# A change to a kernel

A Trainium2 kernel in Tile for eight cores. Each change is traced through the code before it is run; then its result is given, and at the end why.

## The inputs

From the reference program:

~~~python
kernel_name = 'mk_seq_preln_d1_jaxref_r8_0c5eb3'
~~~

The reference program's inputs, by name, type and shape, before any split over the cores:

~~~text
L0_attn_x: bfloat16 [32, 256, 128]
L0_attn_Wq: bfloat16 [128, 128]
L0_attn_Wk: bfloat16 [128, 128]
L0_attn_Wv: bfloat16 [128, 128]
L0_attn_Wo: bfloat16 [128, 128]
L0_ffn_gate_kernel: bfloat16 [128, 16]
L0_ffn_gate_bias: bfloat16 [16]
L0_ffn_w_gate: bfloat16 [16, 128, 64]
L0_ffn_w_up: bfloat16 [16, 128, 64]
L0_ffn_w_down: bfloat16 [16, 64, 128]
L0_ffn_sw_gate: bfloat16 [128, 128]
L0_ffn_sw_up: bfloat16 [128, 128]
L0_ffn_sw_down: bfloat16 [128, 128]
~~~

## The kernel

This version passes the check below.

~~~python
import ml_dtypes
import numpy as np
import concourse.bass as bass
import concourse.tile as tile
from concourse import mybir
from concourse.libnrt import PhysicalAddress, get_dma_mask_from_physical, logical_to_physical_core_id
from concourse.kernels.custom_comms.operand import DstId, remote_transfer
BF = mybir.dt.bfloat16
FH = mybir.dt.float16
F32 = mybir.dt.float32
ALU = mybir.AluOpType
ACTF = mybir.ActivationFunctionType
AX = mybir.AxisListType
DVE_HEADS = 5
ENG = mybir.EngineType
CORES = ("core_a", "core_b", "hbm")
def input_shard_spec():
    return {"L0_attn_x": (CORES, None, None)}
def _tables():
    ident = np.eye(128, dtype=np.float32)
    p = np.arange(128)[:, None] % 64
    up = (np.arange(128)[:, None] >= 64)
    i = np.arange(64)[None, :]
    own = (i >= p).astype(np.float32)
    nxt = (p > i).astype(np.float32)
    m0 = np.concatenate([np.where(up, nxt, own), np.where(up, own, nxt)], 1)
    m1 = np.concatenate([np.where(up, 0.0, own), np.where(up, own, nxt)], 1)
    heads = (((np.arange(128)[:, None] // 8) % 4) == np.arange(4)[None, :]).astype(np.float32)
    tie = np.broadcast_to(np.arange(16) * -1.2e-7, (128, 16)).astype(np.float32)
    return (np.concatenate([ident, m0, m1], 1).astype(ml_dtypes.bfloat16), ident.astype(np.float16),
            np.concatenate([heads, tie], 1).astype(np.float32))
def kernel(tc, ins, outs):
    nc = tc.nc
    out = outs[0]
    x = ins["L0_attn_x"]
    tb_b, tb_h, tb_f = _tables()
    table_b = nc.inline_tensor(tb_b, "table_b")
    table_h = nc.inline_tensor(tb_h, "table_h")
    table_f = nc.inline_tensor(tb_f, "table_f")
    comb_dram = nc.dram_tensor("comb_dram", [2, 16, 512], BF)
    from contextlib import ExitStack
    with ExitStack() as es:
        const = es.enter_context(tc.sbuf_pool(name="const", bufs=1))
        work = es.enter_context(tc.sbuf_pool(name="work", bufs=2))
        big = es.enter_context(tc.psum_pool(name="big", bufs=2))
        acc = es.enter_context(tc.psum_pool(name="acc", bufs=1))
        tr = acc
        nc.scalar.preload_act_table_set("natural_log_exp_and_others")
        xs = const.tile([128, 8, 128], BF, name="xs")
        xv = x[:, :, :].rearrange("b (p k) c -> p b k c", k=2)
        xb = xs[:].rearrange("p (b k) c -> p b k c", k=2)
        wn = const.tile([128, 4, 128], BF, name="wn")
        cb_t = const.tile([128, 384], BF, name="cb_t")
        idh = const.tile([128, 128], FH, name="idh")
        cf = const.tile([128, 20], F32, name="cf")
        W = {nm: ins["L0_attn_W" + nm][:, :] for nm in "qkvo"}
        nc.sync.dma_start(out=xb[:, 0], in_=xv[:, 0])
        nc.scalar.dma_start(out=cb_t[:], in_=table_b[:, :])
        nc.gpsimd.dma_start(out=idh[:], in_=table_h[:, :])
        nc.sync.dma_start(out=wn[:, 0, :], in_=W["q"])
        nc.scalar.dma_start(out=wn[:, 1, :], in_=W["k"])
        nc.gpsimd.dma_start(out=xb[:, 2], in_=xv[:, 2])
        nc.sync.dma_start(out=xb[:, 1], in_=xv[:, 1])
        nc.scalar.dma_start(out=wn[:, 2, :], in_=W["v"])
        nc.gpsimd.dma_start(out=xb[:, 3], in_=xv[:, 3])
        nc.sync.dma_start(out=cf[:], in_=table_f[:, :])
        nc.sync.dma_start(out=wn[:, 3, :], in_=W["o"])
        gk = const.tile([128, 16], BF, name="gk")
        nc.sync.dma_start(out=gk[:], in_=ins["L0_ffn_gate_kernel"][:, :])
        gb = const.tile([128, 16], BF, name="gb")
        nc.sync.dma_start(out=gb[:], in_=ins["L0_ffn_gate_bias"][:].partition_broadcast(128))
        wg = const.tile([128, 9, 128], BF, name="wg")
        wu = const.tile([128, 9, 128], BF, name="wu")
        wd = const.tile([128, 9, 128], BF, name="wd")
        for w, a, bnm in ((wg, "w_gate", "sw_gate"), (wu, "w_up", "sw_up")):
            nc.sync.dma_start(out=w[:, 0:8, :].rearrange("p a (e m) -> p (a e) m", e=2),
                              in_=ins["L0_ffn_" + a][:, :, :].rearrange("e h m -> h e m"))
            nc.sync.dma_start(out=w[:, 8, :], in_=ins["L0_ffn_" + bnm][:, :])
        nc.sync.dma_start(out=wd[:, 0:8, :], in_=ins["L0_ffn_w_down"][:, :, :].flatten_outer_dims().rearrange("(a p) h -> p a h", p=128))
        nc.sync.dma_start(out=wd[:, 8, :], in_=ins["L0_ffn_sw_down"][:, :])
        idb = cb_t[:, 0:128]
        msk = cb_t[:, 128:384].rearrange("p (k f) -> p k f", k=2)
        vz = const.tile([128, 4, 2, 16, 9], FH, name="vz")
        vf = const.tile([128, 8, 16, 9], FH, name="vf")
        zero = const.tile([128, 512], BF, name="zero")
        bias = const.tile([128, 16], F32, name="bias")
        kc = const.tile([128, 4], F32, name="kc")
        nc.vector.memset(kc[:, 0:2], 1e-5)
        nc.vector.memset(kc[:, 2:4], -0.5)
        nc.vector.memset(vf[:, :, :, 8], 1.0)
        nc.vector.memset(zero[:], 0.0)
        nc.gpsimd.memset(vz[0:64, :, 1], 0.0)
        nc.gpsimd.memset(vz[64:128, :, 0], 0.0)
        xn = const.tile([128, 8, 128], FH, name="xn")
        xnT = const.tile([128, 1024], FH, name="xnT")
        kT = const.tile([128, 1024], FH, name="kT")
        qT = const.tile([128, 1024], FH, name="qT")
        qm = const.tile([128, 4, 1024], FH, name="qm")
        wt = const.tile([128, 4, 128], BF, name="wt")
        x1 = const.tile([128, 8, 128], F32, name="x1")
        xn2T = const.tile([128, 8, 128], FH, name="xn2T")
        lg = const.tile([128, 8, 16], F32, name="lg")
        mine = const.tile([128, 8, 128], BF, name="mine")
        every = [const.tile([128, 8, 512], BF, name="every%d" % k) for k in range(2)]
        scale = float(1.0 / np.sqrt(8.0))
        st_, mv_, rs_ = {}, {}, {}
        def ln_stats(key, src):
            st = work.tile([128, 2, 6], F32, name="st", bufs=3)
            mv = work.tile([128, 2, 2], F32, name="mv", bufs=3)
            for k in range(2):
                nc.vector.bn_stats(out=st[:, k, :], in_=src[:, k, :])
                nc.vector.bn_aggr(out=mv[:, k, :], in_=st[:, k, :])
            mv_[key] = mv
        def ln_rstd(key, pool=False):
            rs = work.tile([128, 2], F32, name="rs", bufs=3)
            mv = mv_[key]
            if pool:
                nc.gpsimd.tensor_tensor(out=rs[:], in0=mv[:, :, 1], in1=kc[:, 0:2], op=ALU.add)
                nc.gpsimd.tensor_tensor(out=rs[:], in0=rs[:], in1=kc[:, 2:4], op=ALU.pow)
            else:
                nc.scalar.activation(out=rs[:], in_=mv[:, :, 1], func=ACTF.Ln, bias=kc[:, 0:1])
                nc.scalar.activation(out=rs[:], in_=rs[:], func=ACTF.Exp, scale=-0.5)
            rs_[key] = rs
        def ln_apply(key, src, dst, eng):
            for k in range(2):
                eng.tensor_scalar(out=dst[:, k, :], in0=src[:, k, :], scalar1=mv_[key][:, k, 0:1], scalar2=rs_[key][:, k:k + 1],
                                  op0=ALU.subtract, op1=ALU.mult)
        def xsb(b):
            return xs[:, 2 * b:2 * b + 2, :]
        def warm(n, dst):
            for _ in range(n):
                nc.tensor.matmul(dst, lhsT=zero[:, 0:128], rhs=zero[:, 0:dst.free_size()], start=False, stop=False, skip_group_check=True)
        hold = {}
        def p_stats(b):
            ln_stats(("a", b), xsb(b))
        def p_rstd(b):
            ln_rstd(("a", b))
        def p_apply(b):
            ln_apply(("a", b), xsb(b), xn[:, 2 * b:2 * b + 2, :], nc.vector)
        def p_tr(b):
            xp = tr.tile([128, 2, 128], FH, name="xp", tag="pre")
            for k in range(2):
                nc.tensor.transpose(xp[:, k, :], xn[:, 2 * b + k, :], idh[:])
            hold["xp", b] = xp
        def p_xnT(b):
            sl = slice(256 * b, 256 * b + 256)
            nc.vector.tensor_copy(out=xnT[:, sl].rearrange("c (p k) -> c p k", k=2), in_=hold["xp", b][:].rearrange("c k p -> c p k"))
        def p_qk(b):
            sl = slice(256 * b, 256 * b + 256)
            qk = acc.tile([128, 2, 256], F32, name="qk", tag="pre")
            for k in range(2):
                nc.tensor.matmul(qk[:, k, :], lhsT=wt[:, k, :], rhs=xnT[:, sl], start=True, stop=True)
            hold["qk", b] = qk
        def p_v(b):
            vp = tr.tile([128, 2, 16, 8], F32, name="vp", tag="ffn" if b < 2 else "pre")
            for k in range(2):
                t = 2 * b + k
                nc.tensor.matmul(vp[:, k].rearrange("p h d -> p (h d)"), lhsT=xnT[:, 128 * t:128 * t + 128], rhs=wt[:, 2, :], start=True, stop=True)
            hold["vp", b] = vp
        def p_qT(b):
            nc.scalar.copy(out=qT[:, 256 * b:256 * b + 256], in_=hold["qk", b][:, 0, :])
        def p_kT(b, eng):
            eng(out=kT[:, 256 * b:256 * b + 256], in_=hold["qk", b][:, 1, :])
        def p_vf(b):
            nc.scalar.copy(out=vf[:, 2 * b:2 * b + 2, :, 0:8].rearrange("p t h d -> p (t h) d"), in_=hold["vp", b][:].rearrange("p t h d -> p (t h) d"))
            nc.gpsimd.tensor_copy(out=vz[0:64, b, 0], in_=vf[0:64, 2 * b])
            nc.gpsimd.tensor_copy(out=vz[64:128, b, 1], in_=vf[64:128, 2 * b])
        def p_qm(b):
            sl = slice(256 * b, 256 * b + 256)
            for j in range(4):
                nc.vector.tensor_scalar(out=qm[:, j, sl], in0=qT[:, sl], scalar1=cf[:, j:j + 1], scalar2=None, op0=ALU.mult)
        o_, pt_, s_ = {}, {}, {}
        def score(u):
            t, rr = u // 2, u % 2
            hf = t % 2
            s = big.tile([128, 2, 4, 128], F32, name="s", tag="big")
            s_[u] = s
            with tc.high_priority():
                for r2 in range(2):
                    r = 2 * rr + r2
                    rows = slice(32 * r, 32 * r + 32)
                    nc.tensor.matmul(s[0:64, r2, :, :], lhsT=kT[rows, 128 * t:128 * t + 64],
                                     rhs=qm[rows, :, 128 * t:128 * t + 128], start=True, stop=True, tile_position=(32 * r, 0))
                    lo = 128 * t + (128 if hf == 0 else 64)
                    base = qm[rows, :, lo:lo + 64]
                    rhs = bass.AP(base.tensor, base.offset, [base.ap[0], base.ap[1], [-64 if hf == 0 else 0, 2], base.ap[2]])
                    nc.tensor.matmul(s[64:128, r2, :, :].rearrange("p j (k i) -> p j k i", k=2), lhsT=kT[rows, 128 * t + 64:128 * t + 128],
                                     rhs=rhs, start=True, stop=True, tile_position=(32 * r, 64))
        def expo(u):
            pt = work.tile([128, 8, 128], BF, name="pt", bufs=4)
            pt_[u] = pt
            e = nc.scalar.activation(out=pt[:], in_=s_[u][:].rearrange("p r j c -> p (r j) c"), func=ACTF.Exp, scale=scale)
            if u >= 14:
                hold.setdefault("exps", []).append(e)
        def mask(u):
            pt = pt_[u]
            mk = msk[:, (u // 2) % 2, :].unsqueeze(1)
            for eng, a, n in ((nc.vector, 0, DVE_HEADS), (nc.gpsimd, DVE_HEADS, 8 - DVE_HEADS)):
                if n:
                    eng.tensor_tensor(out=pt[:, a:a + n, :], in0=pt[:, a:a + n, :], in1=mk.to_broadcast([128, n, 128]), op=ALU.mult)
        def values(u):
            t, rr = u // 2, u % 2
            b, hf = t // 2, t % 2
            if u % 4 == 0:
                o = acc.tile([128, 2, 16, 9], F32, name="o", tag="o")
                o_[b] = o
                nc.tensor.matmul(o[:].rearrange("p t h d -> p (t h d)"), lhsT=zero[:, 0:128], rhs=zero[:, 0:288], start=True, stop=False, skip_group_check=True)
            o, pt = o_[b], pt_[u]
            for k in range(8):
                h = 8 * rr + k
                if hf == 0:
                    nc.tensor.matmul(o[0:64, :, h, :], lhsT=pt[:, k, 0:64], rhs=vz[:, b, :, h, :], start=False, stop=False, skip_group_check=True)
                    nc.tensor.matmul(o[64:128, 0, h, :], lhsT=pt[:, k, 64:128], rhs=vf[:, t, h, :], start=False, stop=True, skip_group_check=True)
                else:
                    nc.tensor.matmul(o[:, 1, h, :], lhsT=pt[:, k, :], rhs=vf[:, t, h, :], start=False, stop=True, skip_group_check=True)
        def f_norm(b):
            o = o_[b]
            rl = work.tile([128, 2, 16], F32, name="rl")
            nc.vector.reciprocal(out=rl[:], in_=o[:, :, :, 8])
            on = work.tile([128, 2, 16, 8], FH, name="on")
            nc.vector.tensor_tensor(out=on[:].rearrange("p t h d -> p (t h) d"), in0=o[:, :, :, 0:8].rearrange("p t h d -> p (t h) d"),
                                    in1=rl[:].rearrange("p t h -> p (t h)").unsqueeze(2).to_broadcast([128, 32, 8]), op=ALU.mult)
            hold["on", b] = on
        def f_otr(b):
            on = hold["on", b]
            op = tr.tile([128, 2, 128], FH, name="op", tag="wo")
            for k in range(2):
                nc.tensor.transpose(op[:, k, :], on[:, k].rearrange("p h d -> p (h d)"), idh[:])
            hold["op", b] = op
        def f_oT(b):
            oT = work.tile([128, 2, 128], FH, name="oT")
            nc.scalar.copy(out=oT[:], in_=hold["op", b][:])
            hold["oT", b] = oT
        def f_wo(b):
            ap = tr.tile([128, 2, 128], F32, name="ap", tag="wo")
            od = hold["oT", b][:].rearrange("c t p -> c (t p)").rearrange("c (p k) -> c k p", k=2)
            for k in range(2):
                nc.tensor.matmul(ap[:, k, :], lhsT=od[:, k, :], rhs=wt[:, 3, :], start=True, stop=True)
            hold["ap", b] = ap
        def f_x1(b):
            xb1 = x1[:, 2 * b:2 * b + 2, :]
            nc.vector.tensor_tensor(out=xb1, in0=hold["ap", b][:], in1=xsb(b), op=ALU.add)
            ln_stats(("f", b), xb1)
        def f_rstd(b):
            ln_rstd(("f", b), pool=(b >= 2))
        def f_apply(b):
            xn2 = work.tile([128, 2, 128], FH, name="xn2")
            ln_apply(("f", b), x1[:, 2 * b:2 * b + 2, :], xn2, nc.vector)
            hold["xn2", b] = xn2
        def f_tr(b):
            xp2 = tr.tile([128, 2, 128], FH, name="xp2", tag="ffn")
            for k in range(2):
                nc.tensor.transpose(xp2[:, k, :], hold["xn2", b][:, k, :], idh[:])
            hold["xp2", b] = xp2
        def f_xT(b):
            nc.vector.tensor_copy(out=xn2T[:, 2 * b:2 * b + 2, :], in_=hold["xp2", b][:])
        def f_lg(b):
            lp = tr.tile([128, 2, 16], F32, name="lp", tag="ffn")
            for k in range(2):
                nc.tensor.matmul(lp[:, k, :], lhsT=xn2T[:, 2 * b + k, :], rhs=gk[:], start=True, stop=True)
            hold["lp", b] = lp
        def f_sig(b):
            lb = lg[:, 2 * b:2 * b + 2, :]
            if b >= 2:
                nc.scalar.activation(out=lb, in_=hold["lp", b][:], func=ACTF.Tanh, scale=0.5)
            else:
                e = nc.scalar.activation(out=lb, in_=hold["lp", b][:], func=ACTF.Exp, scale=-1.0)
                hold.setdefault("exps", []).append(e)
        def f_sg2(b):
            lb = lg[:, 2 * b:2 * b + 2, :]
            if b >= 2:
                nc.vector.tensor_scalar(out=lb, in0=lb, scalar1=0.5, scalar2=0.5, op0=ALU.mult, op1=ALU.add)
            else:
                nc.vector.tensor_scalar(out=lb, in0=lb, scalar1=1.0, scalar2=None, op0=ALU.add)
                nc.vector.reciprocal(out=lb, in_=lb)
        cbs = {}
        def router(hb):
            T = 4
            e = lg[:, 4 * hb:4 * hb + 4, :]
            sc = work.tile([128, T, 16], F32, name="sc")
            nc.vector.tensor_tensor(out=sc[:], in0=e, in1=bias[:].unsqueeze(1).to_broadcast([128, T, 16]), op=ALU.add)
            yield
            s2 = sc[:].rearrange("p t (g k) -> p (t g) k", k=2)
            hi = work.tile([128, T * 8], F32, name="hi")
            ps = work.tile([128, T * 8], F32, name="ps")
            nc.vector.tensor_tensor(out=hi[:], in0=s2[:, :, 0], in1=s2[:, :, 1], op=ALU.max)
            yield
            nc.vector.tensor_tensor(out=ps[:], in0=s2[:, :, 0], in1=s2[:, :, 1], op=ALU.add)
            yield
            h2 = hi[:].rearrange("p (g k) -> p g k", k=2)
            p2 = ps[:].rearrange("p (g k) -> p g k", k=2)
            gs = work.tile([128, T * 4], F32, name="gs")
            nc.vector.tensor_tensor(out=gs[:], in0=h2[:, :, 0], in1=h2[:, :, 1], op=ALU.add)
            yield
            nc.vector.tensor_tensor(out=gs[:], in0=gs[:], in1=p2[:, :, 0], op=ALU.max)
            yield
            nc.vector.tensor_tensor(out=gs[:], in0=gs[:], in1=p2[:, :, 1], op=ALU.max)
            yield
            g2 = gs[:].rearrange("p (g k) -> p g k", k=2)
            gh = work.tile([128, T * 2], F32, name="gh")
            gl = work.tile([128, T * 2], F32, name="gl")
            nc.vector.tensor_tensor(out=gh[:], in0=g2[:, :, 0], in1=g2[:, :, 1], op=ALU.max)
            yield
            nc.vector.tensor_tensor(out=gl[:], in0=g2[:, :, 0], in1=g2[:, :, 1], op=ALU.min)
            yield
            gh2 = gh[:].rearrange("p (g k) -> p g k", k=2)
            gl2 = gl[:].rearrange("p (g k) -> p g k", k=2)
            ta = work.tile([128, T], F32, name="ta")
            tb = work.tile([128, T], F32, name="tb")
            nc.vector.tensor_tensor(out=ta[:], in0=gh2[:, :, 0], in1=gh2[:, :, 1], op=ALU.min)
            yield
            nc.vector.tensor_tensor(out=tb[:], in0=gl2[:, :, 0], in1=gl2[:, :, 1], op=ALU.max)
            yield
            nc.vector.tensor_tensor(out=ta[:], in0=ta[:], in1=tb[:], op=ALU.max)
            yield
            gm = work.tile([128, T, 4], F32, name="gm")
            nc.vector.tensor_tensor(out=gm[:], in0=gs[:].rearrange("p (t g) -> p t g", g=4),
                                    in1=ta[:].unsqueeze(2).to_broadcast([128, T, 4]), op=ALU.is_ge)
            yield
            mk = work.tile([128, T, 16], F32, name="mk")
            nc.vector.tensor_tensor(out=mk[:].rearrange("p t (g k) -> p (t g) k", k=4), in0=sc[:].rearrange("p t (g k) -> p (t g) k", k=4),
                                    in1=gm[:].rearrange("p t g -> p (t g)").unsqueeze(2).to_broadcast([128, T * 4, 4]), op=ALU.mult)
            yield
            t8 = work.tile([128, T, 8], F32, name="t8")
            for t in range(T):
                nc.vector.max(out=t8[:, t, :], in_=mk[:, t, :])
            yield
            sm = work.tile([128, T], F32, name="sm")
            nc.vector.tensor_reduce(out=sm[:], in_=t8[:, :, 0:4], axis=AX.X, op=ALU.add)
            yield
            nc.vector.tensor_scalar(out=sm[:], in0=sm[:], scalar1=1e-20, scalar2=None, op0=ALU.add)
            yield
            nc.vector.reciprocal(out=sm[:], in_=sm[:])
            yield
            ge = work.tile([128, T, 16], F32, name="ge")
            nc.vector.tensor_tensor(out=ge[:], in0=mk[:], in1=t8[:, :, 3:4].to_broadcast([128, T, 16]), op=ALU.is_ge)
            yield
            nc.vector.scalar_tensor_tensor(out=ge[:], in0=ge[:], scalar=2.5, in1=mk[:], op0=ALU.mult, op1=ALU.mult)
            yield
            cw = work.tile([128, 16, T], BF, name="cw")
            nc.vector.tensor_tensor(out=cw[:].rearrange("p e t -> p t e"), in0=ge[:], in1=sm[:].unsqueeze(2).to_broadcast([128, T, 16]), op=ALU.mult)
            yield
            cp = acc.tile([64, 128], BF, name="cp", tag="ffn")
            nc.tensor.transpose(cp[:], cw[:].rearrange("p e t -> p (e t)"), idb)
            cT = work.tile([64, 128], BF, name="cT")
            nc.vector.tensor_copy(out=cT[:], in_=cp[:])
            yield
            nc.sync.dma_start(out=comb_dram[hb].rearrange("e (t p) -> (e t) p", p=128), in_=cT[:])
            cb = const.tile([128, 8, 512], BF, name="cb%d" % hb)
            v = comb_dram[hb].rearrange("(a e) n -> e a n", e=2)
            for a0 in (0, 4):
                for sd in range(2):
                    nc.sync.dma_start(out=cb[64 * sd:64 * sd + 64, a0:a0 + 4, :], in_=v[sd, a0:a0 + 4].unsqueeze(0).to_broadcast([64, 4, 512]))
            cbs[hb] = cb
        gu_, hh_, y_ = {}, {}, {}
        def gate_up(hb, a):
            rhs = xn2T[:, 4 * hb:4 * hb + 4, :].rearrange("p t c -> p (t c)")
            gu = big.tile([128, 2, 512], F32, name="gu", tag="big")
            nc.tensor.matmul(gu[:, 0, :], lhsT=wg[:, a, :], rhs=rhs, start=True, stop=True)
            nc.tensor.matmul(gu[:, 1, :], lhsT=wu[:, a, :], rhs=rhs, start=True, stop=True)
            gu_[hb, a] = gu
        def hidden(hb, a):
            gu = gu_[hb, a]
            sg = work.tile([128, 512], BF, name="sg", bufs=6)
            act = nc.scalar.activation(out=sg[:], in_=gu[:, 0, :], func=ACTF.Silu)
            for other in hold["exps"]:
                tc.add_manual_dep(act.ins, other.ins.name, mybir.DependencyInfo(mybir.DependencyClass.NoSync, mybir.DependencyReason.DATA))
            hh = work.tile([128, 512], BF, name="hh", bufs=10)
            if hb == 0 or a in (1, 3, 5, 6):
                ub = work.tile([128, 512], BF, name="ub", bufs=6)
                nc.scalar.copy(out=ub[:], in_=gu[:, 1, :])
                eng = nc.gpsimd if hb == 0 and a in (3, 0, 2, 5, 4) else nc.vector
                eng.tensor_tensor(out=hh[:], in0=ub[:], in1=sg[:], op=ALU.mult)
            else:
                nc.vector.tensor_tensor(out=hh[:], in0=gu[:, 1, :], in1=sg[:], op=ALU.mult)
            hh_[hb, a] = hh
        def combine(hb, a):
            hh = hh_[hb, a]
            if a < 8:
                eng = nc.gpsimd if a in ((), (0, 5))[hb] else nc.vector
                eng.tensor_tensor(out=hh[:], in0=hh[:], in1=cbs[hb][:, a, :], op=ALU.mult)
        def down(hb, a, first, last):
            if first:
                y = acc.tile([128, 4, 128], F32, name="y", tag=("o", "pre")[hb])
                y_[hb] = y
                nc.tensor.matmul(y[:].rearrange("p t c -> p (t c)"), lhsT=zero[:, 0:128], rhs=zero[:], start=True, stop=False, skip_group_check=True)
            y, hh = y_[hb], hh_[hb, a]
            for t in range(4):
                nc.tensor.matmul(y[:, t, :], lhsT=hh[:, 128 * t:128 * t + 128], rhs=wd[:, a, :], start=False, stop=last, skip_group_check=True)
            if last:
                nc.vector.tensor_tensor(out=mine[:, 4 * hb:4 * hb + 4, :], in0=y[:], in1=x1[:, 4 * hb:4 * hb + 4, :], op=ALU.add)
        cc = es.enter_context(tc.collective(replica_groups=[list(range(8))], shared_outs=[every[0][:], every[1][:]], sems=14))
        ov = out[:, :, :].rearrange("(r h b) (p k) c -> h p r b (k c)", r=8, h=2, k=2)
        def send(hb):
            src = mine[:, 4 * hb:4 * hb + 4, :]
            flat = src.rearrange("p t c -> p (t c)")
            for arm in tc.SwitchCoreId([ENG.Pool, ENG.SP]):
                rank = arm.logical % 8
                root = logical_to_physical_core_id(arm.logical - rank, arm.node_id_4, trn_type="TRN2")
                if rank:
                    pa = PhysicalAddress.from_phys(root)
                    cc.remote_dma_fused([remote_transfer(dst_ids=[DstId(rid=pa.rid, pnc=pa.pnc)],
                                                         dma_engine_mask=get_dma_mask_from_physical(arm.pa.phys, root),
                                                         remote_sem=cc.sems[7 * hb + rank - 1].sem, src=flat, dst=every[hb][:, rank, :])])
                else:
                    cc.wait_entry_barrier(synchronizes=[])
                    nc.sync.dma_start(out=ov[hb, :, 0], in_=src.rearrange("p (b k) c -> p b (k c)", k=2))
                    for r in range(1, 8):
                        peer = logical_to_physical_core_id(arm.logical + r, arm.node_id_4, trn_type="TRN2")
                        got = every[hb][:, r, :]
                        cc.wait_inc(cc.sems[7 * hb + r - 1], bin(get_dma_mask_from_physical(peer, arm.pa.phys)).count("1"), acquire=[got])
                        nc.sync.dma_start(out=ov[hb, :, r], in_=got.rearrange("p (b f) -> p b f", b=2))
        with tc.manual_schedule(engines={ENG.PE, ENG.SP}):
            idle = acc.tile([128, 512], F32, name="idle", tag="o")
            nc.tensor.matmul(idle[:], lhsT=zero[:, 0:128], rhs=zero[:], start=True, stop=True, skip_group_check=True)
            warm(4, idle[:])
            wtp = tr.tile([128, 4, 128], BF, name="wtp", tag="wo")
            for k in range(3):
                nc.tensor.transpose(wtp[:, k, :], wn[:, k, :], idb)
            warm(1, idle[:])
            p_stats(0)
            p_rstd(0)
            nc.scalar.copy(out=wt[:, 0:3, :], in_=wtp[:, 0:3, :])
            p_apply(0)
            p_tr(0)
            warm(3, idle[:])
            p_xnT(0)
            p_qk(0)
            p_v(0)
            warm(4, idle[:])
            p_qT(0)
            p_kT(0, nc.vector.tensor_copy)
            p_qm(0)
            score(0)
            score(1)
            expo(0)
            p_stats(1)
            p_rstd(1)
            p_apply(1)
            p_tr(1)
            warm(1, idle[:])
            p_xnT(1)
            p_qk(1)
            p_vf(0)
            p_qT(1)
            p_kT(1, nc.scalar.copy)
            mask(0)
            p_qm(1)
            p_v(1)
            expo(1)
            nc.tensor.transpose(wtp[:, 3, :], wn[:, 3, :], idb)
            p_vf(1)
            nc.scalar.copy(out=wt[:, 3, :], in_=wtp[:, 3, :])
            warm(2, idle[:])
            mask(1)
            nc.gpsimd.tensor_add(out=bias[:], in0=cf[:, 4:20], in1=gb[:])
        with tc.manual_schedule(engines={ENG.SP}):
            act, dve, pe = {}, {}, {}
            def at(d, step, f, *a):
                d.setdefault(step, []).append((f, a))
            for b in (2, 3):
                z = 4 * (b - 2)
                at(dve, z, p_stats, b)
                at(act, z + 1, p_rstd, b)
                at(dve, z + 2, p_apply, b)
                at(pe, z + 2, p_tr, b)
                at(dve, z + 3, p_xnT, b)
                at(pe, z + 3, p_qk, b)
                at(pe, z + 3, p_v, b)
                at(act, z + 4, p_qT, b)
                at(act, z + 4, p_kT, b, nc.scalar.copy)
                at(act, z + 4, p_vf, b)
                at(dve, z + 5, p_qm, b)
            for b in range(4):
                z = 4 * b
                for d, k, f in ((dve, 5, f_norm), (pe, 5, f_otr), (act, 6, f_oT), (pe, 6, f_wo), (dve, 7, f_x1), (act, 8, f_rstd),
                                (dve, 8, f_apply), (pe, 8, f_tr), (dve, 9, f_xT), (pe, 9, f_lg), (act, 10, f_sig), (dve, 10, f_sg2)):
                    at(d, z + k, f, b)
            def run(d, step):
                for f, a in d.get(step, []):
                    f(*a)
            order = (8, 1, 3, 0, 2, 5, 4, 6, 7)
            moe = [(hb, a) for hb in range(2) for a in order]
            LAG = 5
            gi = [0]
            chains = []
            def drain(n):
                for _ in range(n):
                    if chains:
                        try:
                            next(chains[0])
                        except StopIteration:
                            chains.pop(0)
            def gate_next():
                if gi[0] < len(moe):
                    gate_up(*moe[gi[0]])
                    gi[0] += 1
            for u in range(16):
                if u > 1:
                    expo(u)
                if u + 2 < 16:
                    score(u + 2)
                run(act, u)
                run(dve, u)
                if u >= 14:
                    gate_next()
                if u > 1:
                    mask(u)
                if u > 0:
                    values(u - 1)
                run(pe, u)
            values(15)
            for u in range(16, 25):
                run(act, u)
                run(dve, u)
                run(pe, u)
            for hb in range(2):
                for _ in router(hb):
                    pass
            for i in range(len(moe) + LAG):
                if i < len(moe):
                    hidden(*moe[i])
                    gate_next()
                if i >= LAG:
                    hb, a = moe[i - LAG]
                    combine(hb, a)
                    down(hb, a, a == order[0], a == order[-1])
                    if a == order[-1]:
                        send(hb)
~~~

## The check

Each version is built for the chip and then run in the instruction-level simulator with its race detector on. The run must end, and the outputs must be finite and agree with the reference within bounds. A version can fail by a data race, a semaphore race, a deadlock, NaN or inf, wrong values, a read of memory that it has not written, or a refusal by the build. The simulator fills memory that was never written with NaN and refuses most reads of bytes that still belong to an earlier tile. Tile gives a tile its slot at its first write; tiles of one tag take their slots in the order in which the code first writes them, while other ready work may be reordered; a deadlock over slots is found when the kernel is built. The race detector takes semaphore waits and drains, with what follows from them, as order. Queue order serves between TensorE's matmuls and transposes, except in the row-tile case below; on another engine it does not order a compute instruction's write after an earlier compute instruction's read, whatever the distance. It also counts as data races, when nothing orders them, two engines on one PSUM bank and 32-partition quadrant, reads included; two matmuls from different row tiles of one tiling mode into one bank and quadrant; and two Pool instructions in which different Q7 cores both read or both write the same 16 partitions, the cores being counted from each operand's start partition. A wait on an engine's compute instruction covers its earlier compute instructions. Most reads of SBUF or PSUM bytes last written under another tensor's name are refused, padding included.

## Change 1, to the kernel above

~~~diff
--- before.py
+++ after.py
@@ -152,7 +152,7 @@
                 nc.tensor.matmul(qk[:, k, :], lhsT=wt[:, k, :], rhs=xnT[:, sl], start=True, stop=True)
             hold["qk", b] = qk
         def p_v(b):
-            vp = tr.tile([128, 2, 16, 8], F32, name="vp", tag="ffn" if b < 2 else "pre")
+            vp = tr.tile([128, 2, 16, 8], F32, name="vp", tag="post" if b < 2 else "pre")
             for k in range(2):
                 t = 2 * b + k
                 nc.tensor.matmul(vp[:, k].rearrange("p h d -> p (h d)"), lhsT=xnT[:, 128 * t:128 * t + 128], rhs=wt[:, 2, :], start=True, stop=True)
@@ -202,7 +202,7 @@
             t, rr = u // 2, u % 2
             b, hf = t // 2, t % 2
             if u % 4 == 0:
-                o = acc.tile([128, 2, 16, 9], F32, name="o", tag="o")
+                o = acc.tile([128, 2, 16, 9], F32, name="o", tag="o", bufs=2)
                 o_[b] = o
                 nc.tensor.matmul(o[:].rearrange("p t h d -> p (t h d)"), lhsT=zero[:, 0:128], rhs=zero[:, 0:288], start=True, stop=False, skip_group_check=True)
             o, pt = o_[b], pt_[u]
@@ -223,7 +223,7 @@
             hold["on", b] = on
         def f_otr(b):
             on = hold["on", b]
-            op = tr.tile([128, 2, 128], FH, name="op", tag="wo")
+            op = tr.tile([128, 2, 128], FH, name="op", tag="post")
             for k in range(2):
                 nc.tensor.transpose(op[:, k, :], on[:, k].rearrange("p h d -> p (h d)"), idh[:])
             hold["op", b] = op
@@ -232,7 +232,7 @@
             nc.scalar.copy(out=oT[:], in_=hold["op", b][:])
             hold["oT", b] = oT
         def f_wo(b):
-            ap = tr.tile([128, 2, 128], F32, name="ap", tag="wo")
+            ap = tr.tile([128, 2, 128], F32, name="ap", tag="post")
             od = hold["oT", b][:].rearrange("c t p -> c (t p)").rearrange("c (p k) -> c k p", k=2)
             for k in range(2):
                 nc.tensor.matmul(ap[:, k, :], lhsT=od[:, k, :], rhs=wt[:, 3, :], start=True, stop=True)
@@ -248,14 +248,14 @@
             ln_apply(("f", b), x1[:, 2 * b:2 * b + 2, :], xn2, nc.vector)
             hold["xn2", b] = xn2
         def f_tr(b):
-            xp2 = tr.tile([128, 2, 128], FH, name="xp2", tag="ffn")
+            xp2 = tr.tile([128, 2, 128], FH, name="xp2", tag="post")
             for k in range(2):
                 nc.tensor.transpose(xp2[:, k, :], hold["xn2", b][:, k, :], idh[:])
             hold["xp2", b] = xp2
         def f_xT(b):
             nc.vector.tensor_copy(out=xn2T[:, 2 * b:2 * b + 2, :], in_=hold["xp2", b][:])
         def f_lg(b):
-            lp = tr.tile([128, 2, 16], F32, name="lp", tag="ffn")
+            lp = tr.tile([128, 2, 16], F32, name="lp", tag="post")
             for k in range(2):
                 nc.tensor.matmul(lp[:, k, :], lhsT=xn2T[:, 2 * b + k, :], rhs=gk[:], start=True, stop=True)
             hold["lp", b] = lp
@@ -340,7 +340,7 @@
             cw = work.tile([128, 16, T], BF, name="cw")
             nc.vector.tensor_tensor(out=cw[:].rearrange("p e t -> p t e"), in0=ge[:], in1=sm[:].unsqueeze(2).to_broadcast([128, T, 16]), op=ALU.mult)
             yield
-            cp = acc.tile([64, 128], BF, name="cp", tag="ffn")
+            cp = acc.tile([64, 128], BF, name="cp", tag="post")
             nc.tensor.transpose(cp[:], cw[:].rearrange("p e t -> p (e t)"), idb)
             cT = work.tile([64, 128], BF, name="cT")
             nc.vector.tensor_copy(out=cT[:], in_=cp[:])
@@ -381,7 +381,7 @@
                 eng.tensor_tensor(out=hh[:], in0=hh[:], in1=cbs[hb][:, a, :], op=ALU.mult)
         def down(hb, a, first, last):
             if first:
-                y = acc.tile([128, 4, 128], F32, name="y", tag=("o", "pre")[hb])
+                y = acc.tile([128, 4, 128], F32, name="y", tag="o", bufs=2)
                 y_[hb] = y
                 nc.tensor.matmul(y[:].rearrange("p t c -> p (t c)"), lhsT=zero[:, 0:128], rhs=zero[:], start=True, stop=False, skip_group_check=True)
             y, hh = y_[hb], hh_[hb, a]
@@ -411,10 +411,10 @@
                         cc.wait_inc(cc.sems[7 * hb + r - 1], bin(get_dma_mask_from_physical(peer, arm.pa.phys)).count("1"), acquire=[got])
                         nc.sync.dma_start(out=ov[hb, :, r], in_=got.rearrange("p (b f) -> p b f", b=2))
         with tc.manual_schedule(engines={ENG.PE, ENG.SP}):
-            idle = acc.tile([128, 512], F32, name="idle", tag="o")
+            idle = acc.tile([128, 512], F32, name="idle", tag="o", bufs=2)
             nc.tensor.matmul(idle[:], lhsT=zero[:, 0:128], rhs=zero[:], start=True, stop=True, skip_group_check=True)
             warm(4, idle[:])
-            wtp = tr.tile([128, 4, 128], BF, name="wtp", tag="wo")
+            wtp = tr.tile([128, 4, 128], BF, name="wtp", tag="post")
             for k in range(3):
                 nc.tensor.transpose(wtp[:, k, :], wn[:, k, :], idb)
             warm(1, idle[:])
@@ -478,7 +478,11 @@
                     at(d, z + k, f, b)
             def run(d, step):
                 for f, a in d.get(step, []):
-                    f(*a)
+                    if f.__name__.startswith("f_"):
+                        with tc.high_priority():
+                            f(*a)
+                    else:
+                        f(*a)
             order = (8, 1, 3, 0, 2, 5, 4, 6, 7)
             moe = [(hb, a) for hb in range(2) for a in order]
             LAG = 5
@@ -515,8 +519,9 @@
                 run(dve, u)
                 run(pe, u)
             for hb in range(2):
-                for _ in router(hb):
-                    pass
+                with tc.high_priority():
+                    for _ in router(hb):
+                        pass
             for i in range(len(moe) + LAG):
                 if i < len(moe):
                     hidden(*moe[i])
~~~

### Trace

1. The diff, in its order.
 - `p_v`: `vp` for b < 2 moves from tag "ffn" to "post"; for b >= 2 it stays on "pre".
 - `values`: `o` keeps tag "o", now with bufs=2.
 - `f_otr`, `f_wo`: `op` and `ap` move from "wo" to "post".
 - `f_tr`, `f_lg`: `xp2` and `lp` move from "ffn" to "post".
 - `router`: `cp` moves from "ffn" to "post".
 - `down`: `y` uses tag "o" with bufs=2 for both halves, instead of "o" and "pre".
 - First block: `idle` gets bufs=2 on "o"; `wtp` moves from "wo" to "post".
 - `run`: functions named `f_...` are issued under `tc.high_priority()`.
 - `router` loops run under `tc.high_priority()`.
 No semaphore, DMA, shape or index changes.

2. PSUM space. Pool `big` has bufs=2. `s` is [128, 2, 4, 128] F32 = 4096 B, which is 2 banks, and `gu` is the same, so `big` holds 4 banks. Pool `acc` had "o", "pre", "ffn" and "wo", one bank each: 4 banks, 8 in all. After the change it has "pre" 1, "o" 2 and "post" 1, again 4. Largest "post" tile: `vp`, 2*16*8*4 = 1024 B, equal to `ap` (2*128*4 = 1024 B) and `wtp` (4*128*2 = 1024 B). `y` and `idle` are 2048 B, exactly one bank. The sum is 8 banks of 8, so space fits.

3. The tag "post" has no `bufs` argument, and the pool is `tc.psum_pool(name="acc", bufs=1)`. It therefore has one slot. Its tiles in order of first write are: `wtp`, `vp`(0), `vp`(1), `op`(0), `ap`(0), `xp2`(0), `lp`(0), and so on, then two `cp`. Each needs every accessor of its predecessor to have been passed before it can take the slot.

4. Question: is `wtp` finished before `vp`(0) is first written? The lines of the first block, in order:
 - `wtp = tr.tile([128, 4, 128], BF, name="wtp", tag="post")`, then `nc.tensor.transpose(wtp[:, k, :], wn[:, k, :], idb)` for k = 0, 1, 2. The k = 0 transpose takes the slot.
 - `nc.scalar.copy(out=wt[:, 0:3, :], in_=wtp[:, 0:3, :])`.
 - `p_tr(0)`, `p_xnT(0)`, `p_qk(0)`, `p_v(0)`. The last writes `vp`(0) on TensorE.
 - much later, after `p_v(1)` and `expo(1)`: `nc.tensor.transpose(wtp[:, 3, :], wn[:, 3, :], idb)`, and then `nc.scalar.copy(out=wt[:, 3, :], in_=wtp[:, 3, :])`.
 So `wtp` has two accessors after `p_v(0)`: a TensorE write and a ScalarE read. Its release depends on all its accessors, those two included.

5. Question: could the late transpose be moved ahead of `vp`(0)? It reads only `wn` and `idb`, loaded by DMA, so its data allow that. But the block is `with tc.manual_schedule(engines={ENG.PE, ENG.SP})`, which keeps TensorE in the order written. `p_v(0)`'s matmul stands ahead of the fourth transpose on the PE stream. `vp`(0) waits for the slot of `wtp`; the slot waits for the fourth transpose; that transpose is behind `vp`(0) on PE. The cycle is closed.

6. Was the cycle open in the kernel before? There `wtp` was on "wo" and `vp`(0), `vp`(1) were on "ffn". The next tile on "wo" was `op`(0), from `f_otr(0)` at step 5 of the second block, after both late accessors of `wtp`. The separate tags were what kept `wtp` alive across `p_v(0)` and `p_v(1)`; merging them removes that.

7. Could the priority hunks rescue it? `tc.high_priority()` was added only in `run` and around `router`, both in the second block. Nothing changes the order in the first block. `vp`(1) in `p_v(1)` also stands before the fourth transpose, so it would meet the same wait.

8. `idle` and tag "o". `idle` is used by `warm` until `warm(2, idle[:])` in the first block. `o`(0) is first written by `values(0)` at u = 1, into the second slot. `o`(1) at u = 5 takes the slot of `idle`, long finished. `o`(2) waits for `f_norm(0)`, and `o`(3) for `f_norm(1)`, both issued earlier. `y`(0) takes the slot of `o`(2) and `y`(1) that of `o`(3), whose readers are in `f_norm`, at steps 13 and 17. No cycle here.

9. The rest of "post" in the second block. `op`(0) at step 5 ends with `f_oT(0)` at step 6 on ScalarE, before `f_wo(0)` in the code. `ap`(0) ends with `f_x1(0)` at 7; `xp2`(0) at 8 ends with `f_xT(0)` at 9; `lp`(0) at 9 ends with `f_sig(0)` at 10. At step 9 the pe list holds `f_lg(0)`, then `f_otr(1)`. `op`(1) waits for `f_sig(0)`, which needs only `lp`(0), so it can proceed. Step 13 repeats this with b = 1 and 2, and the last `lp`(3) at 21 ends at 22, ahead of `cp`. This chain is more serial than before but has no loop.

10. `y`(1) leaving "pre". "pre" now ends with `vp`(3). The first matmul of each `y` has start=True over its own full bank, so it clears its own bits only, and `y`(0) is in another bank. Values are unaffected.

11. Weighing. Space, the "o" tag and the later "post" chain close. The certain fault, met while slots are assigned at build, is the one slot shared by `wtp` and `vp`(0): `vp`(0) must wait for a `wtp` transpose that the manual order puts behind it on TensorE. The only doubt is whether the manual schedule might let that transpose ahead, which its purpose speaks against. The forecast is a deadlock over slots, found when the kernel is built.

Verdict before the run: it deadlocks (chance of passing: 4 in 100).

### Result

The version deadlocked.

~~~text
concourse.bass_interp.DeadlockException: Deadlock detected!
Tile o_409 (needed by I-410, InstMatmult from kernel.py::207) is waiting for a slot of tag 'o' (without tag= or offset=, a tile's tag is its name) of pool 'acc' (bufs=2); all of that tag's slots are held by idle_164, o_289.
Tile vp_197 (needed by I-198, InstMatmult from kernel.py::158) is waiting for a slot of tag 'post' of pool 'acc' (bufs=1); all of that tag's slots are held by wtp_170.
If the tiles on a line above must be live at the same time, raise bufs= for their tag or give some of them another tag.
Core 0, ins I-199, InstMatmult from kernel.py::158 deadlocked waiting for instruction I-198, InstMatmult from kernel.py::158 to start in instruction I-199
Core 0, ins I-200, InstMatmult from kernel.py::132 deadlocked waiting for instruction I-199, InstMatmult from kernel.py::158 to start in instruction I-200
Core 0, ins I-201, InstMatmult from kernel.py::132 deadlocked waiting for instruction I-200, InstMatmult from kernel.py::132 to start in instruction I-201
Core 0, ins I-202, InstMatmult from kernel.py::132 deadlocked waiting for instruction I-201, InstMatmult from kernel.py::132 to start in instruction I-202
Core 0, ins I-211, InstMatmult from kernel.py::182 deadlocked waiting for instruction I-203, InstMatmult from kernel.py::132 to start in instruction I-211
Core 0, ins I-212, InstMatmult from kernel.py::187 deadlocked waiting for instruction I-211, InstMatmult from kernel.py::182 to start in instruction I-212
Core 0, ins I-213, InstMatmult from kernel.py::182 deadlocked waiting for instruction I-211, InstMatmult from kernel.py::182 to start in instruction I-213
Core 0, ins I-213, InstMatmult from kernel.py::182 deadlocked waiting for instruction I-212, InstMatmult from kernel.py::187 to start in instruction I-213
Core 0, ins I-214, InstMatmult from kernel.py::187 deadlocked waiting for instruction I-213, InstMatmult from kernels/tile_own_8
~~~

## Trying a fix

Steps 4 and 5 found this: `vp_197`, needed by I-198, waits for the one "post" slot, held by `wtp_170`. `o_409` (I-410) is a follow-on, since `warm(2, idle[:])` behind I-198 keeps `idle_164` live. The message is cut. `wtp` needs a slot separate from `vp`.

~~~diff
--- before.py
+++ after.py
@@ -415,5 +415,5 @@
             nc.tensor.matmul(idle[:], lhsT=zero[:, 0:128], rhs=zero[:], start=True, stop=True, skip_group_check=True)
             warm(4, idle[:])
-            wtp = tr.tile([128, 4, 128], BF, name="wtp", tag="post")
+            wtp = tr.tile([128, 4, 128], BF, name="wtp", tag="o", bufs=2)
             for k in range(3):
                 nc.tensor.transpose(wtp[:, k, :], wn[:, k, :], idb)
~~~

`idle` and `wtp` take the two "o" slots; both have their last use written in the first block, before the first write of `o`(0) in the code. `vp`(0) finds "post" free. The total stays 8 banks. Later, `op`(1) waits for `f_sig(0)`, written after it, but neither TensorE nor ScalarE is in manual order there. The remaining risk is a race or deadlock from the `tc.high_priority()` reordering, unseen until now. A pass is more likely than not. Chance of passing: 80 in 100.

The patched version passed the check.

The run confirms that one line cures the fault and that the `tc.high_priority()` reordering brings no race or deadlock in the check; the patched version was not run on a chip. Every merge onto "post" except that of `wtp` stays. Given up is the free "o" slot for `o`(0), which now waits until `idle` or `wtp` ends. Giving the fourth transpose its own "post" tile is another place to mend.

## Why change 1 failed

Tile releases a tile's slot only after all of its accessors, and `tc.manual_schedule(engines={ENG.PE, ENG.SP})` keeps TensorE in written order. A tile that shares a single slot therefore cannot be first written on TensorE ahead of an accessor of its predecessor on that engine. Before the change `vp` for b < 2 was on "ffn", and the next tile on "wo" after `wtp` was `op`(0), written after both late accessors.

On a chip. The build stops while the instructions are being ordered, so no program exists and nothing reaches a chip.

The trace in hindsight. The forecast was right, and by the true cause; steps 4 and 5 decided it and hold. Step 8 found no cycle on "o", and the wait that the message lists there is a consequence, not a second loop. The doubt left in step 11, whether the manual schedule might let the late transpose ahead, is settled: it did not. Steps 9 and 10 are supported by the patched version, which keeps the lines they discuss and passed. Step 8's closing of "o" carries over with one more early tile on that tag.

To carry over. When pool tags are merged, list for each tile its accessors in the code. Where a manual schedule fixes an engine's order, check that the tile that needs its slot (with one slot, the next tile of the tag) is not first written on that engine ahead of an accessor that runs on the same engine or needs a later instruction of it.
